# A change to a kernel

A Trainium2 kernel in raw Bass. Each change is traced through the code before it is run; then its result is given, and at the end why.

## The inputs

From the reference program:

~~~python
kernel_name = 'mk_macaron_d1_jaxref_r4_9c28f5'
_drawn_inputs = setup_inputs
def setup_inputs(seed: int=0):
    np.random.seed(seed)
    _w = jnp.asarray
    def _L0_attn_setup():
        import jax, jax.numpy as jnp
        import numpy as np
        E = 256
        HID = 256
        H = 16
        D = HID // H
        ROPE_BASE = 10000.0
        def _rope(t):
            S = t.shape[2]
            inv_freq = 1.0 / ROPE_BASE ** (jnp.arange(0, D, 2, dtype=jnp.float32) / D)
            ang = jnp.arange(S, dtype=jnp.float32)[:, None] * inv_freq[None, :]
            cos, sin = (jnp.cos(ang), jnp.sin(ang))
            t1, t2 = (t[..., 0::2], t[..., 1::2])
            r1 = t1 * cos - t2 * sin
            r2 = t1 * sin + t2 * cos
            return jnp.stack([r1, r2], axis=-1).reshape(t.shape).astype(t.dtype)
        key = jax.random.key(seed)
        ks = jax.random.split(key, 7)
        sc_in = 1.0 / np.sqrt(E)
        sc_hid = 1.0 / np.sqrt(HID)
        return {'x': jax.random.normal(ks[0], (2, 512, E), dtype=jnp.float32), 'Wq': jax.random.normal(ks[1], (HID, E), dtype=jnp.float32) * sc_in, 'Wk': jax.random.normal(ks[2], (HID, E), dtype=jnp.float32) * sc_in, 'Wv': jax.random.normal(ks[3], (HID, E), dtype=jnp.float32) * sc_in, 'bv': jax.random.normal(ks[4], (HID,), dtype=jnp.float32) * sc_in, 'Wo': jax.random.normal(ks[5], (E, HID), dtype=jnp.float32) * sc_hid, 'bo': jax.random.normal(ks[6], (E,), dtype=jnp.float32) * sc_hid}
    _L0_attn_in = _L0_attn_setup()
    def _L0_ffn_setup():
        import jax, jax.numpy as jnp
        import numpy as np
        import math
        BETA = 0.9
        THRESHOLD = 1.0
        NUM_STEPS = 5
        ALPHA = 2.0
        @jax.custom_vjp
        def spike_fn(u):
            return (u > 0).astype(u.dtype)
        def _spike_fwd(u):
            return (spike_fn(u), u)
        def _spike_bwd(u, g):
            s = jnp.pi / 2.0 * ALPHA * u
            return (g * (ALPHA / 2.0) / (1.0 + s * s),)
        spike_fn.defvjp(_spike_fwd, _spike_bwd)
        key = jax.random.key(seed)
        k1, k2, k3 = jax.random.split(key, 3)
        n_embd = 256
        x = jax.random.normal(k1, (4, 512, n_embd), dtype=jnp.float32)
        W_fc = jax.random.normal(k2, (4 * n_embd, n_embd), dtype=jnp.float32) / math.sqrt(n_embd)
        W_proj = jax.random.normal(k3, (n_embd, 4 * n_embd), dtype=jnp.float32) / math.sqrt(4 * n_embd)
        return {'x': x, 'W_fc': W_fc, 'W_proj': W_proj}
    _L0_ffn_in = _L0_ffn_setup()
    _d = {'L0_attn_x': _L0_attn_in['x'], 'L0_attn_Wq': _L0_attn_in['Wq'], 'L0_attn_Wk': _L0_attn_in['Wk'], 'L0_attn_Wv': _L0_attn_in['Wv'], 'L0_attn_bv': _L0_attn_in['bv'], 'L0_attn_Wo': _L0_attn_in['Wo'], 'L0_attn_bo': _L0_attn_in['bo'], 'L0_ffn_W_fc': _L0_ffn_in['W_fc'], 'L0_ffn_W_proj': _L0_ffn_in['W_proj']}
    _x0 = _d['L0_attn_x']
    _d['L0_attn_x'] = jax.random.normal(jax.random.fold_in(jax.random.key(seed), 1), (2, 2048, 256), dtype=_x0.dtype)
    del _x0
    return _d
def setup_inputs(seed=0):
    import zlib
    import numpy as np
    out = dict(_drawn_inputs(seed))
    spreads = {}
    factors = {}
    for name, (base, spread) in spreads.items():
        noise = np.random.default_rng([zlib.crc32(name.encode()), seed]).standard_normal(out[name].shape)
        drawn = base * np.exp(spread * noise) if base else spread * noise
        out[name] = jnp.asarray(drawn.astype(out[name].dtype))
    for name, factor in factors.items():
        out[name] = (out[name] * factor).astype(out[name].dtype)
    return out
~~~

## The kernel

This version passes the check below. Parts that the changes do not touch are left out, as marked.

~~~python
import numpy as np
import concourse.bass as bass
from concourse import mybir
from contextlib import ExitStack
F32 = mybir.dt.float32
F32R = mybir.dt.float32r
BF16 = mybir.dt.bfloat16
ALU = mybir.AluOpType
ACT = mybir.ActivationFunctionType
AX = mybir.AxisListType
P = 128
E = 256
EC = E // P
F = 1024
FC = F // P
B = 2
S = 2048
TOK = B * S
CH = 512
T = CH // P
NC = TOK // CH
H = 16
D = 16
G = 4
NG = H // G
EPS = 1e-5
BETA = 0.9
THRESHOLD = 1.0
STEPS = 5
HB = 4
LAG = 3
QS, KS = (0, 0, 1), (0, 1, 0)
NT = len(QS)
KR = NT * D
NEG = -3.0e38
# ... lines 36 to 45 left out
        low, high = (int(np.array(v, np.float32).view(np.int32)) for v in (0.0, 8.0 * THRESHOLD))
# ... lines 47 to 54 left out
LEVELS = spike_levels()
def ffn_phase(nc, first, src, dst, w, io, shared):
    tag = "a" if first else "c"
    with ExitStack() as ctx:
        def sb(name, shape, dt=F32):
            return ctx.enter_context(nc.sbuf_tensor(f"{name}_{tag}", shape, dt))
        def pb(name, shape, dt=F32):
            return ctx.enter_context(nc.psum_tensor(f"{name}_{tag}", shape, dt))
        def sem(name):
            return ctx.enter_context(nc.semaphore(f"{name}_{tag}"))
        PN = 3 * E if first else E
# ... lines 66 to 68 left out
        xin = sb("xin", [P, T, E])
        xn = sb("xn", [P, T, E])
        xT_hi, xT_lo = sb("xT_hi", [P, EC, CH], F32R), sb("xT_lo", [P, EC, CH], F32R)
        mT_hi, mT_lo = sb("mT_hi", [P, EC, CH], F32R), sb("mT_lo", [P, EC, CH], F32R)
        stats, mv, ln = sb("stats", [P, T, 6]), sb("mv", [P, T, 2]), sb("ln", [P, 6, T])
        relu, hsq = sb("relu", [P, 2, CH]), sb("hsq", [P, 2, CH])
        h_hi, h_lo = sb("h_hi", [P, HB, CH], F32R), sb("h_lo", [P, HB, CH], F32R)
        y = sb("y", [P, T * E])
        count = sb("count", [P, T * E], BF16)
        xres = sb("xres", [P, T, E])
        xsum = sb("xsum", [P, T, E])
        if first:
            mstats, mmv, mln = sb("mstats", [P, T, 6]), sb("mmv", [P, T, 2]), sb("mln", [P, 6, T])
            table = sb("table", [P, 3, S])
            turned, rot = sb("turned", [P, 2, 2, CH]), sb("rot", [P, 2, 2, CH])
            qk_hi, qk_lo = sb("qk_hi", [P, 2, 2, CH], F32R), sb("qk_lo", [P, 2, 2, CH], F32R)
# ... lines 85 to 92 left out
            split = [("o", sb("stage_o", [P, EC * E])[:, :], proj_hi, proj_lo)]
        tps, yps = pb("tps", [P, EC, CH]), pb("yps", [P, T, E])
        ups, gps = pb("ups", [P, 2, CH]), pb("gps", [P, 2, CH])
        norm_steps = ("stats", "aggr", "var", "std", "rec", "sq", "err", "fix", "rstd", "norm", "T", "hi", "evac")
        names = ["w_in_" + n for n, _, _, _ in split]
        names += ["const_in", "w_hi", "w_lo", "x_in", "res_in", "up_done", "relu_done", "hi_done",
                  "sq_done", "lo_done", "down_done", "y_evac", "spike", "sum_done", "sum_out"]
        names += ["pre_" + n for n in norm_steps]
        if first:
            names += ["mid_" + n for n in norm_steps]
            names += ["table_in", "proj_done", "turn_done", "rot_done", "part_hi", "part_lo", "v_evac", "v_out", "qk_out0", "qk_out1"]
# ... lines 104 to 107 left out
        CONSTS = 16 * (1 if first else 2)
        def rows(ap, c):
            return ap[bass.ds(c * CH, CH), :].rearrange("(t p) e -> p t e", p=P)
        def wait(eng, name, value):
            if not isinstance(value, int) or value > 0:
                eng.wait_ge(s[name], value)
        def pipeline(body):
            for n in range(NC + (3 if first else 2)):
                body(n, lambda k: 0 <= n - k < NC)
        block = ctx.enter_context(nc.Block())
        @block.sync
        def _(sp):
            def load_weight(i):
                name, st, _, _ = split[i]
                sp.dma_start(st.rearrange("p (c n) -> p c n", n=w[name].shape[1]),
                             w[name].rearrange("(c p) n -> p c n", p=P)).then_inc(s["w_in_" + name], 16)
            if first:
                sp.dma_start(xin[:, :, :], rows(src, 0)).then_inc(s["x_in"], 16)
                load_weight(0)
            else:
                sp.dma_start(ain[:, :, :], rows(io["attn"], 0)).then_inc(s["a_in"], 16)
                load_weight(0)
                sp.dma_start(xin[:, :, :], rows(src, 0)).then_inc(s["x_in"], 16)
            sp.dma_start(ident[:, :], w["ident"]).then_inc(s["const_in"], 16)
            if not first:
# ... lines 133 to 137 left out
            def load_x(c):
                wait(sp, "pre_norm" if first else "xb_done", c)
                sp.dma_start(xin[:, :, :], rows(src, c)).then_inc(s["x_in"], 16)
            def load_attn(c):
                wait(sp, "a_T", c)
                sp.dma_start(ain[:, :, :], rows(io["attn"], c)).then_inc(s["a_in"], 16)
            def load_rest(c):
                wait(sp, "sum_done", c)
                if not first:
                    wait(sp, "x2_out", 16 * (c + 1))
                sp.dma_start(xres[:, :, :], rows(src if first else io["x2"], c)).then_inc(s["res_in"], 16)
            def store_sum(c):
                wait(sp, "sum_done", c + 1)
                sp.dma_start(rows(dst, c), xsum[:, :, :]).then_inc(s["sum_out"], 16)
            def store_x2(c):
                wait(sp, "x2_done", c + 1)
                sp.dma_start(rows(io["x2"], c), x2[:, :, :]).then_inc(s["x2_out"], 16)
            def store_v(c):
                wait(sp, "v_evac", c + 1)
                sp.dma_start(rows(io["v"], c), v[:, :, :]).then_inc(s["v_out"], 16)
            def store_parts(c, x):
                wait(sp, "part_lo", 2 * c + x + 1)
                for a, tile in enumerate((qk_hi, qk_lo)):
                    for ab in range(2):
                        out = io["qkT"][a, x].rearrange("(h ab i) t -> ab h i t", h=H, ab=2)
                        sp.dma_start(out[ab, :, :, c * CH:(c + 1) * CH], tile[:, x, ab, :].bitcast(F32))\
                          .then_inc(s[f"qk_out{x}"], 16)
            def body(n, has):
                if first:
                    if has(1) and n == 1:
                        load_rest(0)
                    if has(2):
                        store_sum(n - 2)
                    if has(1) and n > 1:
                        load_rest(n - 1)
                    if has(3):
                        store_parts(n - 3, 0)
                    if has(-2):
                        load_x(n + 2)
                    if has(3):
                        store_v(n - 3)
                        store_parts(n - 3, 1)
                else:
                    if has(-2):
                        load_attn(n + 2)
                        load_x(n + 2)
                    if has(2):
                        store_sum(n - 2)
                    if has(1):
                        load_rest(n - 1)
                    if has(-1):
                        store_x2(n + 1)
# ... lines 190 to 195 left out
            pipeline(body)
            wait(sp, "sum_out", 16 * NC)
            if first:
                wait(sp, "v_out", 16 * NC)
                wait(sp, "qk_out0", 64 * NC)
                wait(sp, "qk_out1", 64 * NC)
            else:
                wait(sp, "x2_out", 16 * NC)
        @block.scalar
        def _(act):
            def std(which, c, l):
                wait(act, which + "_var", c + 1)
                act.activation(l[:, 1, :], l[:, 0, :], ACT.Sqrt).then_inc(s[which + "_std"], 1)
            def high(which, c, hi, bank=tps):
                wait(act, which + "_T", c + 1)
                if which == "mid":
                    wait(act, "proj_done", 3 * c)
                act.activation(hi[:, :, :], bank[:, :, :], ACT.Copy).then_inc(s[which + "_hi"], 1)
            def v_evac(c):
                wait(act, "proj_done", 3 * c + 3)
                wait(act, "v_out", 16 * c)
                act.activation(v[:, :, :], gps[:, :, :].rearrange("p g (t e) -> p (g t) e", e=E), ACT.Copy)\
                    .then_inc(s["v_evac"], 1)
            def part_high(c, x):
                wait(act, "rot_done", 4 * c + 2 * x + 2)
                wait(act, f"qk_out{x}", 64 * c)
                act.activation(qk_hi[:, x, :, :], rot[:, x, :, :], ACT.Copy).then_inc(s["part_hi"], 1)
            def body(it, has):
                for f in range(FC):
                    if f == LAG and has(1):
                        wait(act, "down_done", FC * it)
                        wait(act, "spike", STEPS * (it - 1))
                        act.activation(y[:, :], yps[:, :, :].rearrange("p t e -> p (t e)"), ACT.Copy)\
                            .then_inc(s["y_evac"], 1)
                    n = it * FC + f
                    if has(0):
                        wait(act, "up_done", n + 1)
                        wait(act, "hi_done", n - 1)
                        act.activation(relu[:, f % 2, :], ups[:, f % 2, :], ACT.Relu).then_inc(s["relu_done"], 1)
                    if has(-1) and f == 7:
                        wait(act, "up_done", FC * it + FC)
                        high("pre", it + 1, xT_hi)
                    if has(0):
                        wait(act, "relu_done", n + 1)
                        wait(act, "lo_done", n - 1)
                        act.activation(hsq[:, f % 2, :], relu[:, f % 2, :], ACT.Square).then_inc(s["sq_done"], 1)
                        wait(act, "down_done", n - HB + 1)
                        act.activation(h_hi[:, f % HB, :], relu[:, f % 2, :], ACT.Square).then_inc(s["hi_done"], 1)
                    if has(-1) and f == (2 if first else 3):
                        std("pre", it + 1, ln)
                    if not first and has(-2) and f == 5:
                        wait(act, "o_done", it + 2)
                        high("a", it + 2, mT_hi, gps)
                    if first:
                        if f == 1 and has(3):
                            part_high(it - 3, 0)
                        if f == 2 and has(2):
                            std("mid", it - 2, mln)
                        if f == 4 and has(3):
                            v_evac(it - 3)
                        if f == 5 and has(2):
                            high("mid", it - 2, mT_hi)
                        if f == 6 and has(3):
                            part_high(it - 3, 1)
            for name, st, hi, _ in split:
                act.wait_ge(s["w_in_" + name], 16)
                act.activation(hi[:, :, :].rearrange("p c n -> p (c n)"), st, ACT.Copy).then_inc(s["w_hi"], 1)
                if name in ("up", "o"):
                    if not first:
                        high("a", 0, mT_hi, gps)
                        std("pre", 0, ln)
                        act.wait_ge(s["o_done"], 1)
                        high("a", 1, mT_hi, gps)
                    else:
                        std("pre", 0, ln)
                    high("pre", 0, xT_hi)
            pipeline(body)
        @block.vector
        def _(dve):
            def norm_stats(which, c, x, st, m, l):
                for t in range(T):
                    dve.bn_stats(st[:, t, :], x[:, t, :]).then_inc(s[which + "_stats"], 1)
                wait(dve, which + "_stats", T * c + T)
                dve.sem_inc(passed_dve, 1)
                for t in range(T):
                    dve.bn_aggr(m[:, t, :], st[:, t, :]).then_inc(s[which + "_aggr"], 1)
                wait(dve, which + "_aggr", T * c + T)
                dve.tensor_scalar(l[:, 0, :], m[:, :, 1], EPS, None, ALU.add).then_inc(s[which + "_var"], 1)
            def norm(which, c, x, o, m, l):
                wait(dve, which + "_std", c + 1)
                dve.reciprocal(l[:, 2, :], l[:, 1, :]).then_inc(s[which + "_rec"], 1)
                wait(dve, which + "_rec", c + 1)
                dve.tensor_tensor(l[:, 3, :], l[:, 2, :], l[:, 2, :], ALU.mult).then_inc(s[which + "_sq"], 1)
                wait(dve, which + "_sq", c + 1)
                dve.tensor_tensor(l[:, 4, :], l[:, 3, :], l[:, 0, :], ALU.mult).then_inc(s[which + "_err"], 1)
                wait(dve, which + "_err", c + 1)
                dve.tensor_scalar(l[:, 5, :], l[:, 4, :], -0.5, 1.5, ALU.mult, ALU.add).then_inc(s[which + "_fix"], 1)
                wait(dve, which + "_fix", c + 1)
                dve.tensor_tensor(l[:, 3, :], l[:, 2, :], l[:, 5, :], ALU.mult).then_inc(s[which + "_rstd"], 1)
                wait(dve, which + "_rstd", c + 1)
                wait(dve, which + "_T", c)
                for t in range(T):
                    last = dve.tensor_scalar(o[:, t, :], x[:, t, :], m[:, t, 0:1], l[:, 3, t:t + 1],
                                             ALU.subtract, ALU.mult)
                last.then_inc(s[which + "_norm"], 1)
            def low(which, c, hi, lo, bank=tps):
                wait(dve, which + "_hi", c + 1)
                dve.tensor_tensor(lo[:, :, :], bank[:, :, :], hi[:, :, :].bitcast(F32), ALU.subtract)\
                   .then_inc(s[which + "_evac"], 1)
            def spikes(c, k):
                if k == 0:
                    wait(dve, "y_evac", c + 1)
                    wait(dve, "sum_done", c)
                    dve.tensor_scalar(count[:, :], y[:, :], LEVELS[0], None, ALU.is_ge).then_inc(s["spike"], 1)
                else:
                    wait(dve, "spike", STEPS * c + k)
                    dve.scalar_tensor_tensor(out=count[:, :], in0=y[:, :], scalar=LEVELS[k], in1=count[:, :],
                                             op0=ALU.is_ge, op1=ALU.add).then_inc(s["spike"], 1)
            def sum_(c):
                wait(dve, "spike", STEPS * (c + 1))
                wait(dve, "res_in", 16 * (c + 1))
                wait(dve, "sum_out", 16 * c)
                dve.scalar_tensor_tensor(out=xsum[:, :, :].rearrange("p t e -> p (t e)"), in0=count[:, :],
                                         scalar=0.5 / STEPS, in1=xres[:, :, :].rearrange("p t e -> p (t e)"),
                                         op0=ALU.mult, op1=ALU.add).then_inc(s["sum_done"], 1)
            def attn_sum(c):
                wait(dve, "o_done", c + 1)
                wait(dve, "xb_done", c + 1)
                wait(dve, "x2_out", 16 * c)
                dve.tensor_tensor(x2[:, :, :].rearrange("p t e -> p (t e)"), gps[:, :, :].rearrange("p g n -> p (g n)"),
                                  xb[:, :, :].rearrange("p t e -> p (t e)"), ALU.add).then_inc(s["x2_done"], 1)
                wait(dve, "x2_done", c + 1)
            def turn_pair(c, x):
                wait(dve, "proj_done", 3 * c + x + 1)
                wait(dve, "rot_done", 4 * c + 2 * x)
                if c == 0 and x == 0:
                    wait(dve, "table_in", 16)
                    wait(dve, "w_lo", 3)
                t0 = c * CH % S
                for m in range(2):
                    dve.tensor_tensor(turned[:, m], gps[:, :, :], table[:, m:m + 2, t0:t0 + CH], ALU.mult)\
                       .then_inc(s["turn_done"], 1)
            def body(it, has):
                for f in range(FC):
                    if not first and f == 1 and has(-1):
                        attn_sum(it + 1)
                    if first and f == 5 and has(2):
                        low("mid", it - 2, mT_hi, mT_lo)
                    if f == 7 and has(-1):
                        low("pre", it + 1, xT_hi, xT_lo)
                    if has(0):
                        n = it * FC + f
                        wait(dve, "sq_done", n + 1)
                        wait(dve, "hi_done", n + 1)
                        wait(dve, "down_done", n - HB + 1)
                        dve.tensor_tensor(h_lo[:, f % HB, :], hsq[:, f % 2, :], h_hi[:, f % HB, :].bitcast(F32),
                                          ALU.subtract).then_inc(s["lo_done"], 1)
                    if not first and f == 6 and has(-2):
                        low("a", it + 2, mT_hi, mT_lo, gps)
                    if f >= LAG and has(1):
                        spikes(it - 1, f - LAG)
                    if f == 0 and has(2):
                        sum_(it - 2)
                    if f == (0 if first else 2) and has(-1):
                        if first:
                            wait(dve, "x_in", 16 * (it + 2))
                        norm_stats("pre", it + 1, xin if first else x2, stats, mv, ln)
                    if first and f == 1 and has(2):
                        wait(dve, "sum_done", it - 1)
                        norm_stats("mid", it - 2, xsum, mstats, mmv, mln)
                    if first and f == 2 and has(3):
                        turn_pair(it - 3, 1)
                    if f == (3 if first else 4) and has(-1):
                        norm("pre", it + 1, xin if first else x2, xn, mv, ln)
                    if first and f == 3 and has(2):
                        norm("mid", it - 2, xsum, xm, mmv, mln)
                    if first and f == 7 and has(2):
                        turn_pair(it - 2, 0)
            def split_low(i):
                _, st, hi, lo = split[i]
                dve.wait_ge(s["w_hi"], i + 1)
                dve.tensor_tensor(lo[:, :, :].rearrange("p c n -> p (c n)"), st,
                                  hi[:, :, :].rearrange("p c n -> p (c n)").bitcast(F32), ALU.subtract)\
                   .then_inc(s["w_lo"], 1)
            if first:
                wait(dve, "x_in", 16)
                norm_stats("pre", 0, xin, stats, mv, ln)
                split_low(0)
                norm("pre", 0, xin, xn, mv, ln)
            else:
                split_low(0)
                low("a", 0, mT_hi, mT_lo, gps)
                attn_sum(0)
                norm_stats("pre", 0, x2, stats, mv, ln)
                norm("pre", 0, x2, xn, mv, ln)
                low("a", 1, mT_hi, mT_lo, gps)
            low("pre", 0, xT_hi, xT_lo)
            if first:
# ... lines 394 to 397 left out
        def _(pool):
            def rotate(c, x):
                n = 4 * c + 2 * x
                wait(pool, "turn_done", n + 2)
                wait(pool, "part_hi", 2 * (c - 1) + x + 1)
                wait(pool, "part_lo", 2 * (c - 1) + x + 1)
                for m, op in enumerate((ALU.subtract, ALU.add)):
                    pool.tensor_tensor(rot[:, x, m, :], turned[:, m, 0, :], turned[:, m, 1, :], op)\
                        .then_inc(s["rot_done"], 1)
                wait(pool, "part_hi", 2 * c + x + 1)
                wait(pool, "rot_done", n + 2)
                wait(pool, f"qk_out{x}", 64 * c)
                pool.tensor_tensor(qk_lo[:, x, :, :], rot[:, x, :, :], qk_hi[:, x, :, :].bitcast(F32), ALU.subtract)\
                    .then_inc(s["part_lo"], 1)
            def add_bias(c):
                wait(pool, "x_in", 16 * (c + 1))
                wait(pool, "x2_done", c)
                pool.tensor_tensor(xb[:, :, :], xin[:, :, :], bias[:, :].unsqueeze(1).broadcast_to([P, T, E]), ALU.add)\
                    .then_inc(s["xb_done"], 1)
            wait(pool, "const_in", CONSTS)
            if first:
                wait(pool, "w_lo", 3)
                for c in range(NC):
                    for x in range(2):
                        rotate(c, x)
            else:
                for c in range(NC):
                    add_bias(c)
        @block.tensor
        def _(pe):
            def up(it, f):
                n = it * FC + f
                if f == 0:
                    wait(pe, "pre_evac", it + 1)
                wait(pe, "relu_done", n - 1)
                for i, (wt, x, c) in enumerate([(a, b, c) for c in range(EC) for a, b in
                                                ((up_hi, xT_hi), (up_hi, xT_lo), (up_lo, xT_hi))]):
                    last = pe.matmul(ups[:, f % 2, :], wt[:, c, f * P:(f + 1) * P], x[:, c, :],
                                     start=(i == 0), stop=(i == 3 * EC - 1))
                last.then_inc(s["up_done"], 1)
            def down(it, f):
                if f == 0:
                    wait(pe, "y_evac", it)
                    if first and isinstance(it, int) and it == 0:
                        wait(pe, "w_lo", 2)
                wait(pe, "lo_done", it * FC + f + 1)
                for t in range(T):
                    for i, (wt, h) in enumerate(((down_hi, h_hi), (down_lo, h_hi), (down_hi, h_lo))):
                        last = pe.matmul(yps[:, t, :], h[:, f % HB, t * P:(t + 1) * P], wt[:, f, :],
                                         start=(f == 0 and i == 0 and t % 2 == 0), stop=(f == FC - 1 and i == 2),
                                         skip_group_check=True)
                last.then_inc(s["down_done"], 1)
            def turn(x, done, bank=tps):
                for t in range(T):
                    for c in range(EC):
                        last = pe.transpose(bank[:, c, t * P:(t + 1) * P], x[:, t, c * P:(c + 1) * P], ident[:, :])
                last.then_inc(s[done], 1)
            def project(out, t, c0, c1):
                for i, (wt, x, c) in enumerate([(a, b, c) for c in range(EC) for a, b in
                                                ((proj_hi, mT_hi), (proj_hi, mT_lo), (proj_lo, mT_hi))]):
                    last = pe.matmul(out, x[:, c, t * P:(t + 1) * P], wt[:, c, c0:c1],
                                     start=(i == 0), stop=(i == 3 * EC - 1))
                return last
            def project_pair(c, x):
                if x == 0:
                    wait(pe, "mid_evac", c + 1)
                    wait(pe, "v_evac", c)
                else:
                    wait(pe, "turn_done", 4 * c + 2)
                for ab in range(2):
                    n0 = (2 * x + ab) * P
                    for i, (wt, x_, k) in enumerate([(a, b, k) for k in range(EC) for a, b in
                                                     ((proj_hi, mT_hi), (proj_hi, mT_lo), (proj_lo, mT_hi))]):
                        last = pe.matmul(gps[:, ab, :], wt[:, k, n0:n0 + P], x_[:, k, :],
                                         start=(i == 0), stop=(i == 3 * EC - 1))
                last.then_inc(s["proj_done"], 1)
            def project_v(c):
                wait(pe, "turn_done", 4 * c + 4)
                for t in range(T):
                    last = project(gps[:, t // 2, (t % 2) * E:(t % 2 + 1) * E], t, 2 * E, 3 * E)
                last.then_inc(s["proj_done"], 1)
            def attn_turn(c):
                wait(pe, "a_in", 16 * (c + 1))
                wait(pe, "x2_done", c)
                turn(ain, "a_T", gps)
            def attn_out(c):
                wait(pe, "a_evac", c + 1)
                for t in range(T):
                    last = project(gps[:, t // 2, (t % 2) * E:(t % 2 + 1) * E], t, 0, E)
                last.then_inc(s["o_done"], 1)
            def body(it, has):
                for f in range(FC):
                    if f > 0 and has(0):
                        up(it, f)
                    if not first and f == 1 and has(-1):
                        attn_out(it + 1)
                    k = 0 if f >= LAG else 1
                    if has(k):
                        down(it - k, (f - LAG) % FC)
                    if first and f == 0 and has(3):
                        project_pair(it - 3, 1)
                    if first and f == 3 and has(3):
                        project_v(it - 3)
                    if first and f == 4 and has(2):
                        wait(pe, "mid_norm", it - 1)
                        turn(xm, "mid_T")
                    if first and f == 6 and has(2):
                        project_pair(it - 2, 0)
                    if f == 6 and has(-1):
                        wait(pe, "pre_norm", it + 2)
                        turn(xn, "pre_T")
                    if f == 0 and has(0):
                        up(it, 0)
                    if not first and f == 5 and has(-2):
                        attn_turn(it + 2)
            wait(pe, "const_in", CONSTS)
            if not first:
# ... lines 515 to 517 left out
                attn_turn(1)
            wait(pe, "pre_norm", 1)
            turn(xn, "pre_T")
            if first:
                wait(pe, "w_lo", 1)
            pipeline(body)
def attention_phase(nc, w, io):
    with ExitStack() as ctx:
        def sb(name, shape, dt=F32):
            return ctx.enter_context(nc.sbuf_tensor(name, shape, dt))
        def pb(name, shape, dt=F32):
            return ctx.enter_context(nc.psum_tensor(name, shape, dt))
        def sem(name):
            return ctx.enter_context(nc.semaphore(name))
        KB = S // P
        NJ = S // CH
        PAIRS = B * NG // 2
        PBUF = 4
        VW = 32
        HR, MB = P // 2, 3
# ... lines 538 to 567 left out
        def step_no(n, j):
            return NJ * n + j
        def exp_units(n, j, i):
            return 80 * n + 4 * j * (j + 1) + 2 * i
        def key_blocks(n, j, i):
            return 40 * n + 2 * j * (j + 1) + i
        SLOTS = NJ * (NJ + 1) * T // 2
        UNITS = [(j, t, 2 * hp + par, k, CH if k < j else P * (t + 1))
                 for j in range(NJ) for t in range(T) for hp in range(G // 2) for k in range(j + 1) for par in range(2)]
        MAX_FROM, MAX_TO = -20, 20
# ... lines 578 to 594 left out
        NEG_OPS = 4
# ... lines 596 to 609 left out
        SUM = 3
        sum_slots = [2 * j * (j + 1) + SUM for j in range(NJ)]
        out_slots = {f + 1: m for m, f in enumerate(found)}
        def due(slots, s):
            return [(ahead, slots[x]) for ahead, x in ((0, s), (1, s - SLOTS)) if x in slots]
        LOADS, SHIFTS = 16 * (NT * (2 + G) + 2), 16 * 4 * (P // VW)
        FREE_P, FREE_S = PBUF, 2
        def wait(eng, sem, value):
            if not isinstance(value, int) or value > 0:
                eng.wait_ge(sem, value)
        def preceding(dn, j):
            return (dn, j - 1) if j else (dn - 1, NJ - 1)
        def exists(i, dn):
            return not isinstance(i, int) or 2 * i + dn < B * NG
# ... lines 624 to 631 left out
        RING, RING_LAST = ring_order(False), ring_order(True)
        PERIOD = len(RING)
        FIRST = [u for x in range(MAX_FROM, SUM + 1) for u in unit_slots[x]]
        START = PERIOD + RING.index(("turn", NJ - 1)) + 1 - len(FIRST)
# ... lines 636 to 647 left out
        def turn_item(dn, j, final):
            return ("turn", NJ) if final else ("turn", (j - 1) % NJ), key_blocks(0, j, SUM)
# ... lines 650 to 658 left out
        def place(i, dn):
            i, dn = i + dn // 2, dn % 2
            return (i // 2) * S, (i % 2) * 2 + dn
# ... lines 662 to 700 left out
            def body(i, dn, j, final):
                n = 2 * i + dn
                if j < 3 and exists(i, dn + 1):
                    if j == 0 and (dn == 0):
                        wait(sp, ones_ok[1], 4)
                    if j == 0 and (dn > 0):
                        sp.wait_ge(s_done, exp_units(n, 0, 0))
                        sp.wait_ge(v_ready, n)
                    load(i, dn + 1, (j,))
                for b in range(T * j + T):
                    if b == SUM and (dn, j) != (0, 0):
                        store(i, dn, j)
                    for ahead, m in due(out_slots, key_blocks(0, j, b)):
                        if exists(i, dn + ahead):
                            shift(i, dn + ahead, m)
                if final:
                    store(i, dn, j, True)
# ... lines 718 to 732 left out
        def _(pool):
            for par in range(2):
                pool.memset(qT[0][HR * par + HR // 2:HR * (par + 1), :, :, :].bitcast(F32), 0.0).then_inc(ones_ok[0], 1)
            for par in range(2):
                pool.memset(qT[1][HR * par + HR // 2:HR * (par + 1), :, :, :].bitcast(F32), 0.0).then_inc(ones_ok[1], 1)
            for par in range(2):
                pool.memset(kT[1][HR * par + HR // 2:HR * (par + 1), :, :].bitcast(F32), 1.0).then_inc(ones_ok[1], 1)
            pool.wait_ge(ones_ok[1], 4)
            for p in range(2):
                pool.memset(v_w[p][:, :, :, :], 0.0).then_inc(v_ones, 1)
                pool.wait_ge(v_ones, 2 * p + 1)
                pool.memset(v_w[p][:, :, :, D:D + 1], 1.0).then_inc(v_ones, 1)
                pool.wait_ge(v_ones, 2 * p + 2)
            def widen(i, dn):
                _, group = place(i, dn)
                pool.wait_ge(vs_in[dn % 2], 16 * (i + dn // 2 + 1))
                pool.sem_inc(passed, 1)
                pool.tensor_tensor(v_w[dn % 2][:, :, :, 0:D],
                                   v_in[dn % 2][:, :, :].rearrange("p k (h d) -> p k h d", d=D),
                                   bias[:, bass.ds(group * (G * D), G * D)].rearrange("p (h d) -> p h d", d=D).unsqueeze(1)
                                   .broadcast_to([P, KB, G, D]), ALU.add).then_inc(v_ready, 1)
            pool.wait_ge(bias_in, 16)
            widen(0, 0)
            def body(i, dn, j, final):
                n = 2 * i + dn
                for a in range(T):
                    pool.wait_ge(exp_done, FREE_S + exp_units(n, j, T * j + a + 1))
                    tile = probs[:, (T * j + a) % PBUF, :, P * a:P * (a + 1)]
                    pool.sem_inc(passed, 1)
                    pool.affine_select(out=tile, in_=tile, compare_op=ALU.is_ge, fill=0.0, base=0,
                                       pattern=[[0, G], [1, P]], channel_multiplier=-1).then_inc(diag_done, 1)
                if j == 1 and exists(i, dn + 1):
                    widen(i, dn + 1)
            steps(pool, body)
        @block.scalar
        def _(act):
            act.sem_inc(exp_done, FREE_S)
            def read_sum(i, dn, j, final=False):
                n = 2 * i + dn
                item, x = turn_item(dn, j, False)
                before, first = (dn, x, item), isinstance(i, int) and (i, dn, j) == (0, 0, 0)
                act.wait_ge(pv_done, FREE_P + key_blocks(n, j, T * j + T))
                if not first:
                    act.wait_ge(max_done, ring(i, *before)[0] + 1)
                act.activation(osum[:, :], o_ps[:, :], ACT.Copy).then_inc(o_read, 1)
            def body(i, dn, j, final):
                n = 2 * i + dn
                for b in range(T * j + T):
                    off = max(0, b - T * j) * P
                    act.wait_ge(pv_done, key_blocks(n, j, b) + 1)
                    for hp in range(2):
                        act.wait_ge(s_done, exp_units(n, j, b) + hp + 1)
                        act.activation(probs[:, b % PBUF, 2 * hp:2 * hp + 2, off:CH], s_ps[hp][:, :, off:CH], ACT.Exp, scale=D ** -0.5)\
                           .then_inc(exp_done, 1)
                    if b == 1 and (dn, j) != (0, 0):
                        read_sum(i, *preceding(dn, j))
                if final:
                    read_sum(i, dn, j)
            steps(act, body)
# ... lines 792 to 853 left out
            def body(i, dn, j, final):
                for b in range(T * j + T):
                    x = key_blocks(0, j, b)
                    slot(i, dn, x, 0)
                    if exists(i, dn + 1):
                        slot(i, dn, x - SLOTS, 1)
                    if b == SUM and (dn, j) != (0, 0):
                        normalise(i, dn, j)
                if final:
                    normalise(i, dn, j, True)
# ... lines 864 to 914 left out
            def body(i, dn, j, final):
                last = T * j + T
                for b in range(last):
                    x = key_blocks(0, j, b)
                    aheads = (0, 1) if exists(i, dn + 1) else (0,)
                    units = [(ahead, u) for ahead in aheads for u in unit_slots.get(x - SLOTS * ahead, [])]
                    def some(quarter):
                        for ahead, u in units[len(units) * quarter // 4:len(units) * (quarter + 1) // 4]:
                            find(i, dn, x, ahead, u)
                    some(0)
                    scores(i, dn, j, b, 0)
                    some(1)
                    scores(i, dn, j, b, 1)
                    some(2)
                    if b >= 2:
                        products(i, dn, j, b - 2)
                    elif (dn, j) != (0, 0):
                        pdn, pj = preceding(dn, j)
                        products(i, pdn, pj, T * pj + T - 2 + b)
                    some(3)
                    if b == SUM and (dn, j) != (0, 0):
                        turn_sum(i, dn, j)
                if final:
                    for b in (last - 2, last - 1):
                        products(i, dn, j, b)
                    turn_sum(i, dn, j, True)
# ... lines 941 to 945 left out
def build(nc, x, w, out):
    x1 = nc.dram_tensor("x1", (TOK, E), F32, kind="Internal").ap()
    v = nc.dram_tensor("v_tok", (TOK, E), F32, kind="Internal").ap()
    qkT = nc.dram_tensor("qkT_parts", (2, 2, E, TOK), F32, kind="Internal").ap()
    attn = nc.dram_tensor("attn_tok", (TOK, E), F32, kind="Internal").ap()
    x2 = nc.dram_tensor("x2_tok", (TOK, E), F32, kind="Internal").ap()
    with ExitStack() as ctx:
        shared = [ctx.enter_context(nc.sbuf_tensor(name, shape, F32R)) for name, shape in
# ... lines 954 to 957 left out
def kernel(L0_attn_x, L0_attn_Wq, L0_attn_Wk, L0_attn_Wv, L0_attn_bv, L0_attn_Wo, L0_attn_bo, L0_ffn_W_fc,
# ... lines 959 to 965 left out
    def table(t):
        return np.tile(t.astype(f32).T, (H, 1))
    def halves(wt):
        m = np.asarray(wt).T.reshape(E, H, D // 2, 2)
        return [m[:, :, :, 0].reshape(E, -1), m[:, :, :, 1].reshape(E, -1)]
# ... lines 971 to 984 left out
    w = {k: nc.dram_tensor(f"in_{k}", a.shape, F32, kind="ExternalInput").ap() for k, a in arrays.items()}
    out = nc.dram_tensor("out", (TOK, E), F32, kind="ExternalOutput").ap()
# ... lines 987 to 990 left out
~~~

## The check

Each version is built for the chip and then run in the instruction-level simulator with its race detector on. The run must end, and the outputs must be finite and agree with the reference within bounds. A version can fail by a data race, a semaphore race, a deadlock, NaN or inf, wrong values, a read of memory that it has not written, or a refusal by the build. The simulator fills memory that was never written with NaN and refuses most reads of bytes that still belong to an earlier tile.

## Change 1, to the kernel above

~~~diff
--- before.py
+++ after.py
@@ -70,7 +70,8 @@
         xn = sb("xn", [P, T, E])
         xT_hi, xT_lo = sb("xT_hi", [P, EC, CH], F32R), sb("xT_lo", [P, EC, CH], F32R)
         mT_hi, mT_lo = sb("mT_hi", [P, EC, CH], F32R), sb("mT_lo", [P, EC, CH], F32R)
-        stats, mv, ln = sb("stats", [P, T, 6]), sb("mv", [P, T, 2]), sb("ln", [P, 6, T])
+        LN = 2 * T if first else T
+        stats, mv, ln = sb("stats", [P, LN, 6]), sb("mv", [P, LN, 2]), sb("ln", [P, 6, LN])
         relu, hsq = sb("relu", [P, 2, CH]), sb("hsq", [P, 2, CH])
         h_hi, h_lo = sb("h_hi", [P, HB, CH], F32R), sb("h_lo", [P, HB, CH], F32R)
         y = sb("y", [P, T * E])
@@ -78,7 +79,6 @@
         xres = sb("xres", [P, T, E])
         xsum = sb("xsum", [P, T, E])
         if first:
-            mstats, mmv, mln = sb("mstats", [P, T, 6]), sb("mmv", [P, T, 2]), sb("mln", [P, 6, T])
             table = sb("table", [P, 3, S])
             turned, rot = sb("turned", [P, 2, 2, CH]), sb("rot", [P, 2, 2, CH])
             qk_hi, qk_lo = sb("qk_hi", [P, 2, 2, CH], F32R), sb("qk_lo", [P, 2, 2, CH], F32R)
@@ -93,10 +93,11 @@
             split = [("o", sb("stage_o", [P, EC * E])[:, :], proj_hi, proj_lo)]
         tps, yps = pb("tps", [P, EC, CH]), pb("yps", [P, T, E])
         ups, gps = pb("ups", [P, 2, CH]), pb("gps", [P, 2, CH])
-        norm_steps = ("stats", "aggr", "var", "std", "rec", "sq", "err", "fix", "rstd", "norm", "T", "hi", "evac")
+        norm_steps = ("norm", "T", "hi", "evac")
         names = ["w_in_" + n for n, _, _, _ in split]
         names += ["const_in", "w_hi", "w_lo", "x_in", "res_in", "up_done", "relu_done", "hi_done",
                   "sq_done", "lo_done", "down_done", "y_evac", "spike", "sum_done", "sum_out"]
+        names += ["stats", "aggr", "var", "std", "rec", "sq", "err", "fix", "rstd"]
         names += ["pre_" + n for n in norm_steps]
         if first:
             names += ["mid_" + n for n in norm_steps]
@@ -114,6 +115,12 @@
         def pipeline(body):
             for n in range(NC + (3 if first else 2)):
                 body(n, lambda k: 0 <= n - k < NC)
+        def columns(q):
+            if not first:
+                return 0, T
+            return (0 if q <= NC - 1 else T), (2 * T if q >= 3 else T)
+        def columns_before(q):
+            return sum(hi - lo for lo, hi in map(columns, range(q)))
         block = ctx.enter_context(nc.Block())
         @block.sync
         def _(sp):
@@ -170,11 +177,10 @@
                         store_sum(n - 2)
                     if has(1) and n > 1:
                         load_rest(n - 1)
-                    if has(3):
-                        store_parts(n - 3, 0)
                     if has(-2):
                         load_x(n + 2)
                     if has(3):
+                        store_parts(n - 3, 0)
                         store_v(n - 3)
                         store_parts(n - 3, 1)
                 else:
@@ -203,9 +209,10 @@
                 wait(sp, "x2_out", 16 * NC)
         @block.scalar
         def _(act):
-            def std(which, c, l):
-                wait(act, which + "_var", c + 1)
-                act.activation(l[:, 1, :], l[:, 0, :], ACT.Sqrt).then_inc(s[which + "_std"], 1)
+            def std(q):
+                lo, hi = columns(q)
+                wait(act, "var", q + 1)
+                act.activation(ln[:, 1, lo:hi], ln[:, 0, lo:hi], ACT.Sqrt).then_inc(s["std"], 1)
             def high(which, c, hi, bank=tps):
                 wait(act, which + "_T", c + 1)
                 if which == "mid":
@@ -241,21 +248,18 @@
                         act.activation(hsq[:, f % 2, :], relu[:, f % 2, :], ACT.Square).then_inc(s["sq_done"], 1)
                         wait(act, "down_done", n - HB + 1)
                         act.activation(h_hi[:, f % HB, :], relu[:, f % 2, :], ACT.Square).then_inc(s["hi_done"], 1)
-                    if has(-1) and f == (2 if first else 3):
-                        std("pre", it + 1, ln)
+                    if f == (2 if first else 3) and (has(-1) or first and has(2)):
+                        std(it + 1)
                     if not first and has(-2) and f == 5:
                         wait(act, "o_done", it + 2)
                         high("a", it + 2, mT_hi, gps)
-                    if first:
-                        if f == 1 and has(3):
+                    if first and f == 6 and has(2):
+                        high("mid", it - 2, mT_hi)
+                    if first and has(3):
+                        if f == 3:
                             part_high(it - 3, 0)
-                        if f == 2 and has(2):
-                            std("mid", it - 2, mln)
-                        if f == 4 and has(3):
+                        if f == 5:
                             v_evac(it - 3)
-                        if f == 5 and has(2):
-                            high("mid", it - 2, mT_hi)
-                        if f == 6 and has(3):
                             part_high(it - 3, 1)
             for name, st, hi, _ in split:
                 act.wait_ge(s["w_in_" + name], 16)
@@ -263,39 +267,44 @@
                 if name in ("up", "o"):
                     if not first:
                         high("a", 0, mT_hi, gps)
-                        std("pre", 0, ln)
+                        std(0)
                         act.wait_ge(s["o_done"], 1)
                         high("a", 1, mT_hi, gps)
                     else:
-                        std("pre", 0, ln)
+                        std(0)
                     high("pre", 0, xT_hi)
             pipeline(body)
         @block.vector
         def _(dve):
-            def norm_stats(which, c, x, st, m, l):
+            def norm_stats(x, c0):
                 for t in range(T):
-                    dve.bn_stats(st[:, t, :], x[:, t, :]).then_inc(s[which + "_stats"], 1)
-                wait(dve, which + "_stats", T * c + T)
+                    dve.bn_stats(stats[:, c0 + t, :], x[:, t, :]).then_inc(s["stats"], 1)
+            def norm_var(q):
+                lo, hi = columns(q)
+                wait(dve, "stats", columns_before(q + 1))
                 dve.sem_inc(passed_dve, 1)
-                for t in range(T):
-                    dve.bn_aggr(m[:, t, :], st[:, t, :]).then_inc(s[which + "_aggr"], 1)
-                wait(dve, which + "_aggr", T * c + T)
-                dve.tensor_scalar(l[:, 0, :], m[:, :, 1], EPS, None, ALU.add).then_inc(s[which + "_var"], 1)
-            def norm(which, c, x, o, m, l):
-                wait(dve, which + "_std", c + 1)
-                dve.reciprocal(l[:, 2, :], l[:, 1, :]).then_inc(s[which + "_rec"], 1)
-                wait(dve, which + "_rec", c + 1)
-                dve.tensor_tensor(l[:, 3, :], l[:, 2, :], l[:, 2, :], ALU.mult).then_inc(s[which + "_sq"], 1)
-                wait(dve, which + "_sq", c + 1)
-                dve.tensor_tensor(l[:, 4, :], l[:, 3, :], l[:, 0, :], ALU.mult).then_inc(s[which + "_err"], 1)
-                wait(dve, which + "_err", c + 1)
-                dve.tensor_scalar(l[:, 5, :], l[:, 4, :], -0.5, 1.5, ALU.mult, ALU.add).then_inc(s[which + "_fix"], 1)
-                wait(dve, which + "_fix", c + 1)
-                dve.tensor_tensor(l[:, 3, :], l[:, 2, :], l[:, 5, :], ALU.mult).then_inc(s[which + "_rstd"], 1)
-                wait(dve, which + "_rstd", c + 1)
+                for t in range(lo, hi):
+                    dve.bn_aggr(mv[:, t, :], stats[:, t, :]).then_inc(s["aggr"], 1)
+                wait(dve, "aggr", columns_before(q + 1))
+                dve.tensor_scalar(ln[:, 0, lo:hi], mv[:, lo:hi, 1], EPS, None, ALU.add).then_inc(s["var"], 1)
+            def norm_scale(q):
+                lo, hi = columns(q)
+                l = ln[:, :, lo:hi]
+                wait(dve, "std", q + 1)
+                dve.reciprocal(l[:, 2, :], l[:, 1, :]).then_inc(s["rec"], 1)
+                wait(dve, "rec", q + 1)
+                dve.tensor_tensor(l[:, 3, :], l[:, 2, :], l[:, 2, :], ALU.mult).then_inc(s["sq"], 1)
+                wait(dve, "sq", q + 1)
+                dve.tensor_tensor(l[:, 4, :], l[:, 3, :], l[:, 0, :], ALU.mult).then_inc(s["err"], 1)
+                wait(dve, "err", q + 1)
+                dve.tensor_scalar(l[:, 5, :], l[:, 4, :], -0.5, 1.5, ALU.mult, ALU.add).then_inc(s["fix"], 1)
+                wait(dve, "fix", q + 1)
+                dve.tensor_tensor(l[:, 3, :], l[:, 2, :], l[:, 5, :], ALU.mult).then_inc(s["rstd"], 1)
+            def norm(which, c, q, x, o, c0):
+                wait(dve, "rstd", q + 1)
                 wait(dve, which + "_T", c)
                 for t in range(T):
-                    last = dve.tensor_scalar(o[:, t, :], x[:, t, :], m[:, t, 0:1], l[:, 3, t:t + 1],
+                    last = dve.tensor_scalar(o[:, t, :], x[:, t, :], mv[:, c0 + t, 0:1], ln[:, 3, c0 + t:c0 + t + 1],
                                              ALU.subtract, ALU.mult)
                 last.then_inc(s[which + "_norm"], 1)
             def low(which, c, hi, lo, bank=tps):
@@ -339,8 +348,6 @@
                 for f in range(FC):
                     if not first and f == 1 and has(-1):
                         attn_sum(it + 1)
-                    if first and f == 5 and has(2):
-                        low("mid", it - 2, mT_hi, mT_lo)
                     if f == 7 and has(-1):
                         low("pre", it + 1, xT_hi, xT_lo)
                     if has(0):
@@ -352,25 +359,40 @@
                                           ALU.subtract).then_inc(s["lo_done"], 1)
                     if not first and f == 6 and has(-2):
                         low("a", it + 2, mT_hi, mT_lo, gps)
+                    if first and f == 6 and has(2):
+                        low("mid", it - 2, mT_hi, mT_lo)
+                    if first and f == 3:
+                        if has(3):
+                            turn_pair(it - 3, 1)
+                        if has(2):
+                            norm("mid", it - 2, it + 1, xsum, xm, T)
+                        if has(-1):
+                            norm("pre", it + 1, it + 1, xin, xn, 0)
                     if f >= LAG and has(1):
                         spikes(it - 1, f - LAG)
                     if f == 0 and has(2):
                         sum_(it - 2)
-                    if f == (0 if first else 2) and has(-1):
-                        if first:
+                    if first:
+                        if f == 0 and has(-1):
                             wait(dve, "x_in", 16 * (it + 2))
-                        norm_stats("pre", it + 1, xin if first else x2, stats, mv, ln)
-                    if first and f == 1 and has(2):
-                        wait(dve, "sum_done", it - 1)
-                        norm_stats("mid", it - 2, xsum, mstats, mmv, mln)
-                    if first and f == 2 and has(3):
-                        turn_pair(it - 3, 1)
-                    if f == (3 if first else 4) and has(-1):
-                        norm("pre", it + 1, xin if first else x2, xn, mv, ln)
-                    if first and f == 3 and has(2):
-                        norm("mid", it - 2, xsum, xm, mmv, mln)
-                    if first and f == 7 and has(2):
-                        turn_pair(it - 2, 0)
+                            norm_stats(xin, 0)
+                        if f == 1:
+                            if has(2):
+                                wait(dve, "sum_done", it - 1)
+                                norm_stats(xsum, T)
+                            if has(-1) or has(2):
+                                norm_var(it + 1)
+                        if f == 0 and has(3):
+                            turn_pair(it - 3, 0)
+                        if f == 2 and (has(-1) or has(2)):
+                            norm_scale(it + 1)
+                    elif has(-1):
+                        if f == 2:
+                            norm_stats(x2, 0)
+                            norm_var(it + 1)
+                        if f == 4:
+                            norm_scale(it + 1)
+                            norm("pre", it + 1, it + 1, x2, xn, 0)
             def split_low(i):
                 _, st, hi, lo = split[i]
                 dve.wait_ge(s["w_hi"], i + 1)
@@ -379,15 +401,19 @@
                    .then_inc(s["w_lo"], 1)
             if first:
                 wait(dve, "x_in", 16)
-                norm_stats("pre", 0, xin, stats, mv, ln)
+                norm_stats(xin, 0)
+                norm_var(0)
                 split_low(0)
-                norm("pre", 0, xin, xn, mv, ln)
+                norm_scale(0)
+                norm("pre", 0, 0, xin, xn, 0)
             else:
                 split_low(0)
                 low("a", 0, mT_hi, mT_lo, gps)
                 attn_sum(0)
-                norm_stats("pre", 0, x2, stats, mv, ln)
-                norm("pre", 0, x2, xn, mv, ln)
+                norm_stats(x2, 0)
+                norm_var(0)
+                norm_scale(0)
+                norm("pre", 0, 0, x2, xn, 0)
                 low("a", 1, mT_hi, mT_lo, gps)
             low("pre", 0, xT_hi, xT_lo)
             if first:
@@ -494,16 +520,18 @@
                     k = 0 if f >= LAG else 1
                     if has(k):
                         down(it - k, (f - LAG) % FC)
-                    if first and f == 0 and has(3):
+                    if first and f == 2 and has(3):
                         project_pair(it - 3, 1)
-                    if first and f == 3 and has(3):
+                    if first and f == 4 and has(3):
                         project_v(it - 3)
-                    if first and f == 4 and has(2):
+                    if first and f == 5 and has(2):
                         wait(pe, "mid_norm", it - 1)
                         turn(xm, "mid_T")
-                    if first and f == 6 and has(2):
+                    if first and f == 7 and has(2):
                         project_pair(it - 2, 0)
                     if f == 6 and has(-1):
+                        if first and has(2):
+                            wait(pe, "mid_evac", it - 1)
                         wait(pe, "pre_norm", it + 2)
                         turn(xn, "pre_T")
                     if f == 0 and has(0):
~~~

### Trace

1. The hunks, in order.
 - `stats`, `mv`, `ln` get `LN` columns: 8 when `first`, else 4. `mstats`, `mmv`, `mln` go.
 - Nine `pre_`/`mid_` semaphore pairs become nine shared ones; `norm`, `T`, `hi`, `evac` keep their prefixes.
 - New `columns(q)` and `columns_before(q)`.
 - SP: `store_parts(n-3, 0)` moves behind `load_x(n+2)`.
 - ACT: `std(q)` covers both norms. `part_high(.,0)` moves f=1 to 3, `v_evac` 4 to 5, mid `high` 5 to 6, `part_high(.,1)` 6 to 5.
 - DVE: the norm is split into `norm_stats`, `norm_var`, `norm_scale`, `norm`. Mid `low` moves to f=6, `turn_pair(.,0)` to f=0 of the next trip, `turn_pair(.,1)` to f=3.
 - The preamble is rewritten to match.
 - PE: pair 1 at f=2, v at f=4, mid turn at f=5, pair 0 at f=7, and a new `mid_evac` wait before the pre turn at f=6.

2. Trip ranges with NC=8 in the first phase: `it` runs 0..10. has(-1) holds for 0..6, has(0) for 0..7, has(2) for 2..9, has(3) for 3..10. The shared step q=it+1 runs when has(-1) or has(2), so it=0..9 and q=1..10, with q=0 in the preamble. No q is skipped, so each `q + 1` wait on `var`, `std`, `rec` and the rest matches one increment per q.

3. Do the column counts match? q=0..2 give (0,4), q=3..7 give (0,8), q=8..10 give (4,8).
 - `norm_var(3)` at it=2 waits for 4+4+4+8=20. Issued so far: pre chunks 0..3 = 16, mid chunk 0 = 4. Equal.
 - q=9, it=8: the wait is 12+40+8=60. Issued: pre 32, mid chunks 0..6 = 28. Equal.
 - q=10: 64 against 32+32.
 - `aggr` counts the same ranges. The third phase gives 4(q+1), q=0..7.
 `wait(dve, "stats", columns_before(q + 1))` is exact.

4. Are columns read before being written? Mid columns 4..7 are first touched by `norm_stats(xsum, T)` at it=2, f=1, and `columns(3)` is the first range to include them. At it=7 the pre half drops out together with the pre stats. `ln[:, :, lo:hi]` then `l[:, 2, :]` is a slice of a slice with matching widths. All operands are SBUF F32, and the total size of the three pairs is unchanged.

5. DVE read-after-write inside the norm: `bn_aggr` follows the `stats` wait, `tensor_scalar` the `aggr` wait, and `reciprocal` the `std` wait. `norm` waits `rstd` q+1 before reading `ln[:, 3, ...]`, which serves both mid and pre. The Trainium skill says that a same-engine read-after-write needs its semaphore; each one here has it. Overwrites: `stats` is rewritten after its `bn_aggr` was waited for. `mv` and `ln[3]` are rewritten a trip later, at f=1 and f=2. Their `norm` readers sit at f=3 of the previous trip on the same strict FIFO queue, and PE's `wait(pe, "pre_norm", it + 2)`, or `mid_norm`, leads to the evacuations that DVE has awaited.

6. ACT against DVE on `ln`: `std(q)` waits `var` q+1 from DVE f=1, and writes `ln[1]` at ACT f=2. `norm_scale(q)` at DVE f=2 comes after the h_lo of f=2, whose inputs ACT issues before `std`. No circle. The old `reciprocal` read of `ln[1]` was awaited through `rec` before `var` of the new q. In the third phase the order is var f=2, std f=3, scale f=4, as before.

7. Can both norms trample `tps`? Trip it=4: PE f=5 turns `xm` chunk 2 into `tps`. The preceding pre chunk 4 was evacuated, since `up(4, 0)` waited `pre_evac` 5. ACT f=6 copies, and DVE f=6 subtracts and raises `mid_evac` to 3. PE f=6 waits `mid_evac` it-1 = 3, then turns `xn` chunk 5. At it=7 there is no pre turn, but pair 0 at f=7 waits `mid_evac` 6. At it=8 the last pre use (chunk 7) was waited for by `up(7, 0)`. No two engines meet in these banks.

8. Can the new `mid_evac` wait deadlock? Before it PE has issued up(it,6) and down(it,3). DVE f=6 needs `sq_done` and `hi_done` of f=6. ACT needs `up_done` of f=6 (issued) and `down_done` 8it+3 (down(it,2), PE f=5). ACT's mid `high` needs `mid_T` from PE f=5 and `proj_done` 3(it-2), the last of which is `project_v(it-3)` at PE f=4. DVE's `low("pre")` comes later, at f=7. The chain ends in issued work.

9. `gps` sequence for chunk c: pair 0 at it=c+2, f=7 (waits `mid_evac` c+1, `v_evac` c); `turn_pair(c,0)` at c+3, f=0 (waits `proj_done` 3c+1); pair 1 at PE f=2 (waits `turn_done` 4c+2); `turn_pair(c,1)` at DVE f=3 (waits `proj_done` 3c+2); v at PE f=4 (waits `turn_done` 4c+4); `v_evac` at ACT f=5 (waits `proj_done` 3c+3). The next pair 0 is at f=7 and waits `v_evac` c+1. Every bank handover is guarded. `mT_hi` of chunk c is replaced at c+3, f=6 behind `proj_done` 3(c+1), and `mT_lo` follows through `mid_hi`.

10. Does PE f=2 stall `y_evac` in a circle? ACT f=3 needs `down_done` 8it, and down(it-1,7) is issued before pair 1 on PE f=2. Pair 1 itself needs DVE f=0: `sum_(it-2)` with `res_in` from SP n=it-1, `x_in` from `load_x(it+1)` at SP n=it-1, and `rot_done` 4c. The last comes from Pool's `rotate(c-1,1)`, which needs only `part_high(c-1,0)` and the stores of earlier trips. No dependency points forward.

11. Pool: `rotate(c,0)` needs `turn_done` 4c+2 (DVE f=0), then `part_hi` 2c+1 (ACT f=3). ACT there waits `rot_done` 4c+2, raised before Pool's own `part_hi` wait. `turn_pair(c,1)` needs only that same `rot_done`. `rotate(c,1)` follows DVE f=3, and ACT f=5 meets it after `v_evac`. `turned` is protected by `rot_done` 4c+2x; `qk_hi` by `qk_out{x}` 64c, whose low store waits `part_lo`, hence also Pool's read.

12. SP n: `store_sum` and `load_rest` need `sum_done` n-1 (DVE f=0), `load_x(n+2)` needs `pre_norm` n+2 (DVE f=3), `store_parts(n-3,0)` needs ACT f=3 and Pool. Then `store_v` needs ACT f=5 and `store_parts(n-3,1)` the second part. None is needed by DVE f=0..3 of the same trip. Had the store stayed ahead of the load, it would merely delay it. Final waits of 64·NC are still met at n=10.

13. Left-out lines 85-92 and 394-397 (staging views, remaining splits) are unchanged. The `w_lo` 3 wait stays in `turn_pair(0,0)`, and Pool waits for it too. They are printed nowhere, but uses of `turned` only move later. Whether a hidden line names a removed semaphore cannot be seen; the visible uses are all converted.

14. Weighing: no fault is found. The riskiest new access is the `xn` transpose into `tps` so soon after the mid transpose, closed by `wait(pe, "mid_evac", it - 1)`. Next is the shared counting over mixed ranges, closed by the sums of step 3. The forecast is a pass.

Verdict before the run: it passes the check (chance of passing: 88 in 100).

### Result

The version passed the check. It also gave the right result on a Trainium2 chip.

## Why change 1 passed

A near version failed with a data race:

~~~text
PsumBankConflict: PSUM bank conflict (core 0): Activation READ(tps_a) and the earlier PE WRITE(tps_a) both use PSUM bank 0, partitions 0-31, and nothing orders them: the earlier instruction is PE instruction #435 and engine Activation is only synchronized with PE instructions through #416.
Prior Instruction I-2376 :  PE Matmult out=[dt.float32@tps_a_set+384:[[1024, 128], [1, 128]]] in=[dt.float32@ident_a_set:[[128, 128], [1, 128]], dt.float32@xmv_a_set+768:[[2048, 128], [1, 128]]] start_tensor_calc=True stop_tensor_calc=True is_transpose=True tile_size=(128, 128) tile_position=(0, 0) 
[cut]
~~~

From that version to this one (the hunks that bear on the fault; 2 others are left out):

~~~diff
--- before.py
+++ after.py
@@ -254,10 +254,10 @@
                         wait(act, "o_done", it + 2)
                         high("a", it + 2, mT_hi, gps)
+                    if first and f == 6 and has(2):
+                        high("mid", it - 2, mT_hi)
                     if first and has(3):
-                        if f == 0:
-                            high("mid", it - 3, mT_hi)
-                        if f == 4:
+                        if f == 3:
                             part_high(it - 3, 0)
-                        if f == 7:
+                        if f == 5:
                             v_evac(it - 3)
                             part_high(it - 3, 1)
@@ -360,6 +360,13 @@
                     if not first and f == 6 and has(-2):
                         low("a", it + 2, mT_hi, mT_lo, gps)
-                    if first and f == 0 and has(3):
-                        low("mid", it - 3, mT_hi, mT_lo)
+                    if first and f == 6 and has(2):
+                        low("mid", it - 2, mT_hi, mT_lo)
+                    if first and f == 3:
+                        if has(3):
+                            turn_pair(it - 3, 1)
+                        if has(2):
+                            norm("mid", it - 2, it + 1, xsum, xm, T)
+                        if has(-1):
+                            norm("pre", it + 1, it + 1, xin, xn, 0)
                     if f >= LAG and has(1):
                         spikes(it - 1, f - LAG)
@@ -520,17 +521,18 @@
                     if has(k):
                         down(it - k, (f - LAG) % FC)
-                    if first and has(3):
-                        if f == 1:
-                            project_pair(it - 3, 0)
-                        if f == 4:
-                            project_pair(it - 3, 1)
-                        if f == 6:
-                            project_v(it - 3)
-                    if f == (5 if first else 6) and has(-1):
+                    if first and f == 2 and has(3):
+                        project_pair(it - 3, 1)
+                    if first and f == 4 and has(3):
+                        project_v(it - 3)
+                    if first and f == 5 and has(2):
+                        wait(pe, "mid_norm", it - 1)
+                        turn(xm, "mid_T")
+                    if first and f == 7 and has(2):
+                        project_pair(it - 2, 0)
+                    if f == 6 and has(-1):
+                        if first and has(2):
+                            wait(pe, "mid_evac", it - 1)
                         wait(pe, "pre_norm", it + 2)
                         turn(xn, "pre_T")
-                    if first and f == 7 and has(2):
-                        wait(pe, "mid_norm", it - 1)
-                        turn(xm, "mid_T")
                     if f == 0 and has(0):
                         up(it, 0)
~~~

The tightest spot is `tps`, shared by the pre and mid transposes. In the near version, PE ran `turn(xn, "pre_T")` at f=5 and `turn(xm, "mid_T")` at f=7. The mid turn waited only `mid_norm`, while ACT still copied the pre result at f=7, behind `wait(act, "up_done", FC * it + FC)` and `pre_T`.

The message fits that pair. After `up(it, 7)`, PE issues 12 `down` matmuls and then the transposes. The write at `tps_a_set+384` from `xmv_a_set+768` is t=3, c=0, the seventh transpose, and 416 + 12 + 7 = 435. #416 is the last matmul of `up(2, 7)`, counted from the start of PE's stream, and `up_done` is what ACT's pre `high` waits for. The message names no ACT instruction, but the mid `high` waits `mid_T`, which would order it after all eight transposes, so the read is the pre `high`.

Here the order is mid first. The mid turn at f=5 follows `up(it, 0)`, whose `wait(pe, "pre_evac", it + 1)` proves the previous pre tile was read by both ACT and DVE. ACT and DVE evacuate mid at f=6, and `wait(pe, "mid_evac", it - 1)` holds the pre turn until then. After the last pre tile, `project_pair(it - 2, 0)` waits `mid_evac` before the next mid turn. The Trainium skill's PSUM page makes two engines on one bank and quadrant at once a collision, so each handover needs a semaphore. That page and the message agree.

The trace in hindsight. The forecast was right. Step 7 decided it: it traces both handovers of `tps`, through `pre_evac` and `mid_evac`, with counts that recompute.

Step 10 is false in "needs only `part_high(c-1,0)` and the stores of earlier trips": `rotate(c-1,1)` also waits `turn_done` 4c, raised by `turn_pair(c-1,1)` at f=3 of the previous trip, and `part_lo`. Step 11 is false in "needs only that same `rot_done`": `turn_pair(c,1)` also waits `proj_done` 3c+2, as step 9 says. Neither alters the outcome.

Step 8 leaves out ACT's `part_high(it-3,1)` ahead of the mid `high`; the passing run settles that no deadlock arises there. Step 13 rested on left-out lines, and the run settles that they name no removed semaphore.

To carry over. When two producers that share a PSUM tile are reordered, check that each one's first write waits for the other's last evacuation; a wait on its own input, such as `mid_norm` in the near version, does not by itself show that the bank was read.
